# A change to a kernel

A Trainium2 kernel in raw Bass. Each change is traced through the code before it is run; then its result is given, and at the end why.

## The inputs

The reference program's inputs, by name, type and shape:

~~~text
L0_attn_hidden_states: float32 [4, 256, 512]
L0_attn_q_codes: int32 [512, 4096]
L0_attn_q_scales: float32 [4, 4096]
L0_attn_k_codes: int32 [512, 1024]
L0_attn_k_scales: float32 [4, 1024]
L0_attn_v_codes: int32 [512, 1024]
L0_attn_v_scales: float32 [4, 1024]
L0_attn_o_codes: int32 [4096, 512]
L0_attn_o_scales: float32 [32, 512]
L0_ffn_W_gate: float16 [1792, 512]
L0_ffn_W_up: float16 [1792, 512]
L0_ffn_W_down: float16 [512, 1792]
~~~

## The kernel

This version passes the check below. Parts that the changes do not touch are left out, as marked.

~~~python
from contextlib import ExitStack
import concourse.bass as bass
from concourse import mybir
F32 = mybir.dt.float32
F32R = mybir.dt.float32r
F16 = mybir.dt.float16
I32 = mybir.dt.int32
ALU = mybir.AluOpType
ACT = mybir.ActivationFunctionType
P = 128
BATCH, SEQ, HID = 4, 256, 512
TOK = BATCH * SEQ
TT = TOK // P
KT = HID // P
NH, NKV = 32, 8
HPG = NH // NKV
FFN = 1792
MT = FFN // P
MH = MT // 2
HALF = 512
NHALF = TOK // HALF
STEPS = 2 * BATCH
UNITS = 1 + HPG
TRI = P + SEQ
SCALE = P ** -0.5
EPS = 1e-5
OFFSET = -8.0
MASKED = -3.0e38
def f(ap):
    return ap.bitcast(F32)
def layer_kernel(nc, x, qc, qs, kc, ks, vc, vs, oc, os_, wg, wu, wd, rope_cos, rope_sin, causal, eye, out):
    v_hi_d = nc.dram_tensor("v_hi_scratch", (NKV, TT, P, P), F32, kind="Internal").ap()
    v_lo_d = nc.dram_tensor("v_lo_scratch", (NKV, TT, P, P), F32, kind="Internal").ap()
    with ExitStack() as whole:
        def sem(name):
            return whole.enter_context(nc.semaphore(name))
# ... lines 37 to 40 left out
        ps_unit = [bank(f"ps_unit{i}") for i in range(2)]
        ps_s = [bank(f"ps_s{i}") for i in range(2)]
        ps_t = [bank(f"ps_t{i}") for i in range(2)]
        ps_pv = bank("ps_pv")
        ps_o = bank("ps_o")
        acc = sb("acc", [P, TT, HID], F32)
        xn_hi = sb("xn_hi", [P, KT, TOK], F32R)
# ... lines 48 to 53 stand in the diff
        ln = sb("ln", [P, 6, TT], F32)
        maxs = sb("maxs", [P, 2, 4], F32)
        nmax = sb("nmax", [P, 2, 4], F32)
# ... lines 57 to 63 stand in the diff
        d_kw, d_qw, d_oc, d_os = sem("d_kw"), sem("d_qw"), sem("d_oc"), sem("d_os")
        d_gu, d_wd = sem("d_gu"), sem("d_wd")
        d_out = sem("d_out")
        ln_bn, ln_mv, ln_var, ln_sqrt, ln_chain = sem("ln_bn"), sem("ln_mv"), sem("ln_var"), sem("ln_sqrt"), sem("ln_chain")
        ln_xn, ln_t, ln_hi, ln_lo = sem("ln_xn"), sem("ln_t"), sem("ln_hi"), sem("ln_lo")
        vw_prod, vw_hi, vw_lo = sem("vw_prod"), sem("vw_hi"), sem("vw_lo")
        v_mm, v_hi, v_lo = sem("v_mm"), sem("v_hi"), sem("v_lo")
        w_prod, w_hi, w_lo = sem("w_prod"), sem("w_hi"), sem("w_lo")
        o_prod, o_hi, o_lo_p, o_lo_v = sem("o_prod"), sem("o_hi"), sem("o_lo_p"), sem("o_lo_v")
        u_mm, u_swap, u_cos, u_sin, u_rot, u_hi, u_lo = (sem(n) for n in ("u_mm", "u_swap", "u_cos", "u_sin", "u_rot", "u_hi", "u_lo"))
        s_mm, s_max, s_neg, s_exp, s_inv, s_nrm = (sem(n) for n in ("s_mm", "s_max", "s_neg", "s_exp", "s_inv", "s_nrm"))
        s_seen = sem("s_seen")
        t_mm, t_hi, t_lo = sem("t_mm"), sem("t_hi"), sem("t_lo")
        pv_mm, pv_hi, pv_lo = sem("pv_mm"), sem("pv_hi"), sem("pv_lo")
        o_mm, o_add = sem("o_mm"), sem("o_add")
        f_wcast, f_gu, f_sg, f_h, f_hi, f_lo, f_dcast, f_dn, f_add = (
            sem(n) for n in ("f_wcast", "f_gu", "f_sg", "f_h", "f_hi", "f_lo", "f_dcast", "f_dn", "f_add"))
# ... lines 81 to 86 left out
        def after_unit(g, half, w):
            return 2 * UNITS * g + (UNITS * half + w + 1)
        def after_weight(g, w):
            return UNITS * g + (w + 1)
        def after_out(g, b, i):
            return TT * g + (2 * b + i + 1)
# ... lines 93 to 105 left out
        def earlier(g):
            return not (isinstance(g, int) and g == 0)
        q_codes = sb("q_codes", [P, HPG, KT, P], I32)
        q_scale = sb("q_scale", [P, HPG, KT, P], F32)
        o_codes = sb("o_codes", [P, HPG, HID], I32)
        o_scale = sb("o_scale", [P, HPG, HID], F32)
        gate_16 = [b.bitcast(F16)[:, 0:MH * KT * P].rearrange("p (m k c) -> p m k c", m=MH, k=KT)
# ... lines 113 to 135 stand in the diff
            dve.wait_ge(ln_chain, k + 2)
            dve.tensor_tensor(b, a, v, ALU.mult).then_inc(ln_chain, 1)
            dve.wait_ge(ln_chain, k + 3)
            dve.tensor_scalar(c, b, -0.5, 1.5, ALU.mult, ALU.add).then_inc(ln_chain, 1)
# ... lines 140 to 175 stand in the diff
            return sb(name, shape, dt, attn_scope)
        k_codes = sba("k_codes", [P, KT, P], I32)
        k_scale = sba("k_scale", [P, KT, P], F32)
        wq_hi = sba("wq_hi", [P, HPG, KT, P], F32R)
        wq_lo = sba("wq_lo", [P, HPG, KT, P], F32R)
        wk_hi = sba("wk_hi", [P, KT, P], F32R)
        wk_lo = sba("wk_lo", [P, KT, P], F32R)
        wo_hi = sba("wo_hi", [P, HPG, HID], F32R)
        wo_lo = sba("wo_lo", [P, HPG, HID], F32R)
        cos_sb = sba("cos_sb", [P, SEQ], F32)
        sin_sb = sba("sin_sb", [P, SEQ], F32)
        mask = sba("mask", [P, SEQ], F32)
        q_hi = sba("q_hi", [P, HPG, NHALF, HALF], F32R)
        q_lo = sba("q_lo", [P, HPG, NHALF, HALF], F32R)
        k_hi = sba("k_hi", [P, NHALF, HALF], F32R)
        k_lo = sba("k_lo", [P, NHALF, HALF], F32R)
        vg_hi = sba("vg_hi", [P, TT, P], F32R)
        vg_lo = sba("vg_lo", [P, TT, P], F32R)
        prob = [sba(f"prob{i}", [P, 2, TRI], F32) for i in range(2)]
        pt_hi = sba("pt_hi", [P, 2, TRI], F32R)
# ... lines 196 to 205 stand in the diff
                return k_codes[:], k_scale[:], wk_hi[:], wk_lo[:]
            return q_codes[:, w - 1], q_scale[:, w - 1], wq_hi[:, w - 1], wq_lo[:, w - 1]
        def u_bufs(half, w):
            if w == 0:
                return k_hi[:, half, :], k_lo[:, half, :]
            return q_hi[:, w - 1, half, :], q_lo[:, w - 1, half, :]
# ... lines 212 to 214 left out
            return ap.rearrange("p (a s) -> p a s", a=2)
        def unit_slot(half, w):
            return (UNITS * half + w) % 2
# ... lines 218 to 233 stand in the diff
                                 ks[bass.ds(g, 1)].rearrange("g n -> (g n)").partition_broadcast(P)).then_inc(d_kw, 16)
                    sp.dma_start(q_codes[:], qc[bass.ds(g, 1)].rearrange("g p h k d -> (g p) h k d")).then_inc(d_qw, 16)
                    sp.dma_start(q_scale[:].rearrange("p h k d -> p (h k d)"),
                                 qs[bass.ds(g, 1)].rearrange("g n -> (g n)").partition_broadcast(P)).then_inc(d_qw, 16)
                def load_oc(g):
                    sp.dma_start(o_codes[:], oc[bass.ds(g, 1)].rearrange("g p h n -> (g p) h n")).then_inc(d_oc, 16)
                def load_os(g):
                    sp.dma_start(o_scale[:].rearrange("p h n -> p (h n)"),
                                 os_[bass.ds(g, 1)].rearrange("g n -> (g n)").partition_broadcast(P)).then_inc(d_os, 16)
                def load_v(g, b):
# ... lines 244 to 264 stand in the diff
                        load_kq(g + 1)
                        sp.wait_ge(o_prod, HPG * g + HPG)
                        load_oc(g + 1)
                    if not first:
                        sp.wait_ge(pv_mm, after_step(g, 0) - 1)
                        load_v(g, BATCH - 1)
                    if not last:
                        sp.wait_ge(o_lo_p, 2 * g + 2)
                        sp.wait_ge(o_lo_v, 2 * g + 2)
                        load_os(g + 1)
                        for b in range(BATCH - 1):
                            sp.wait_ge(pv_mm, after_step(g, 2 * b + 1))
# ... lines 277 to 286 left out
            def _(act):
                def copy(out, in_):
                    return act.activation(out, in_, ACT.Copy)
                def unit_swap(g, half, w):
                    n = unit_slot(half, w)
                    act.wait_ge(u_mm, after_unit(g, half, w))
                    if earlier(g) or half or w >= 2:
                        act.wait_ge(u_lo, after_unit(g, half, w) - 2)
                    copy(rot[n][0:64, :], ps_unit[n][64:128, :]).then_inc(u_swap, 1)
                    copy(rot[n][64:128, :], ps_unit[n][0:64, :]).then_inc(u_swap, 1)
                def unit_hi(g, half, w):
                    hi, _ = u_bufs(half, w)
# ... lines 299 to 304 stand in the diff
                    act.wait_ge(w_prod, after_weight(g, w))
# ... lines 306 to 327 stand in the diff
                        if (not first or s >= 2) and s - 2 < STEPS:
                            act.wait_ge(pv_mm, after_step(g, s - 2))
# ... lines 330 to 335 stand in the diff
                                if not first or s >= 2:
                                    act.wait_ge(pv_mm, after_step(g, s - 2))
                                copy(pt_hi[:, j, :], ps_t[j][:, 0:TRI]).then_inc(t_hi, 1)
                        if s < STEPS:
# ... lines 340 to 346 left out
                        for dg, half, w in pending:
                            unit_hi(g + dg, half, w)
                        pending = units_of(s, last)
                        for w in weights_of(s, last):
# ... lines 351 to 360 stand in the diff
                        for dg, half, w in pending:
                            unit_swap(g + dg, half, w)
                groups(act, body)
            @block.vector
            def _(dve):
                def lo_part(out, full, hi):
                    return dve.tensor_tensor(out, full, f(hi), ALU.subtract)
                def product(codes, scale):
                    return dve.scalar_tensor_tensor(out=scale, in0=codes, scalar=OFFSET, in1=scale, op0=ALU.add, op1=ALU.mult)
                def weight_prod(g, w):
                    codes, scale, _, _ = w_bufs(w)
                    dve.wait_ge(d_kw if w == 0 else d_qw, 32 * (g + 1))
                    product(codes, scale).then_inc(w_prod, 1)
                def out_prod(g, h):
                    dve.wait_ge(d_oc, 16 * (g + 1))
                    dve.wait_ge(d_os, 16 * (g + 1))
                    product(o_codes[:, h, :], o_scale[:, h, :]).then_inc(o_prod, 1)
                def unit_rotate(g, half, w):
                    n = unit_slot(half, w)
                    dve.wait_ge(u_swap, 2 * after_unit(g, half, w))
                    if earlier(g) or half or w:
                        dve.wait_ge(u_rot, after_unit(g, half, w) - 1)
                    dve.tensor_tensor(two(rot_a[:]), two(ps_unit[n][:]), twice(cos_sb), ALU.mult).then_inc(u_cos, 1)
# ... lines 384 to 406 stand in the diff
                    dve.tensor_tensor(tile, tile, ps_o[:], ALU.add).then_inc(o_add, 1)
                def body(g, first, last):
                    pending = [] if first else [(0, 0, UNITS - 1)]
                    for s in range(STEPS + (3 if last else 0)):
                        out_now = s % 2 == 0 and (not first or s >= 4)
                        if out_now:
                            add_out(g, s // 2 - 2, 0)
                        if (not first or s >= 2) and s - 2 < STEPS:
# ... lines 415 to 420 stand in the diff
                                    dve.wait_ge(t_mm, after_head(g, s - 2, j))
                                dve.wait_ge(s_mm, after_head(g, s, j))
                                dve.sem_inc(s_seen, 1)
                                for i in range(2):
                                    c = 2 * j + i
                                    dve.tensor_tensor_reduce(
                                        out=prob[s % 2][:, j, cols[i]], in0=ps_s[j][:, cols[i]],
                                        in1=mask[:, P:SEQ] if i == 0 else mask[:], scale=1.0, scalar=-3.4e38,
                                        op0=ALU.add, op1=ALU.max, accum_out=maxs[:, s % 2, c:c + 1]).then_inc(s_max, 1)
                            for j in range(2):
                                dve.wait_ge(s_max, after_tile(g, s, j, 1))
                                dve.tensor_scalar(nmax[:, s % 2, 2 * j:2 * j + 2], maxs[:, s % 2, 2 * j:2 * j + 2],
                                                  -SCALE, None, ALU.mult).then_inc(s_neg, 1)
# ... lines 434 to 448 left out
                        if s < STEPS:
# ... lines 450 to 452 left out
                            for j in range(2):
                                dve.wait_ge(s_inv, after_head(g, s, j))
                                for i in range(2):
                                    p = prob[s % 2][:, j, cols[i]]
                                    c = 2 * j + i
# ... lines 458 to 463 stand in the diff
                        pending = units[-1:]
                groups(dve, body)
            @block.gpsimd
            def _(pool):
                def lo_part(out, full, hi):
                    return pool.tensor_tensor(out, full, f(hi), ALU.subtract)
                def unit_sin(g, half, w):
                    n = unit_slot(half, w)
                    pool.wait_ge(u_swap, 2 * after_unit(g, half, w))
                    pool.tensor_tensor(two(rot[n][:]), two(rot[n][:]), twice(sin_sb), ALU.mult).then_inc(u_sin, 1)
                def unit_lo(g, half, w):
                    hi, lo = u_bufs(half, w)
                    pool.wait_ge(u_hi, after_unit(g, half, w))
                    lo_part(lo, rot[unit_slot(half, w)][:], hi).then_inc(u_lo, 1)
                def weight_lo(g, w):
# ... lines 479 to 493 stand in the diff
                        for dg, half, w in pending:
                            unit_lo(g + dg, half, w)
                        pending = units_of(s, last)
                        for w in weights_of(s, last):
                            weight_lo(g + 1, w)
                        if s == 2:
                            for h in (0, 1):
                                pool.wait_ge(o_hi, HPG * g + h + 1)
                                lo_part(wo_lo[:, h, :], o_scale[:, h, :], wo_hi[:, h, :]).then_inc(o_lo_p, 1)
# ... lines 503 to 506 left out
            def _(pe):
                def three(out, a_hi, a_lo, b_hi, b_lo, first, last):
                    pe.matmul(out, a_hi, b_hi, start=first, stop=False)
                    pe.matmul(out, a_hi, b_lo, start=False, stop=False)
                    return pe.matmul(out, a_lo, b_hi, start=False, stop=last)
                def project(g, half, w):
                    _, _, hi, lo = w_bufs(w)
                    n = unit_slot(half, w)
# ... lines 515 to 543 stand in the diff
                        pe.wait_ge(o_add, after_out(g, b, i) - 1)
                    gw = g if b >= 0 else g - 1
                    for h in range(HPG):
# ... lines 547 to 551 left out
                        mm = three(ps_o[:], at_hi[:, b % 2, h, q], at_lo[:, b % 2, h, q], wo_hi[:, h, :], wo_lo[:, h, :],
                                   h == 0, h == HPG - 1)
                    mm.then_inc(o_mm, 1)
# ... lines 555 to 575 left out
                def values(g, s, first):
# ... lines 577 to 581 left out
                    for n in range(2):
# ... lines 583 to 586 left out
                        mm = three(out, vg_hi[:, 2 * b + n, :], vg_lo[:, 2 * b + n, :],
                                   pt_hi[:, :, kcols], pt_lo[:, :, kcols], n == 0, n == 1)
                    mm.then_inc(pv_mm, 1)
                def body(g, first, last):
                    for s in range(STEPS + (3 if last else 0)):
# ... lines 592 to 600 left out
                        for dg, half, w in units_of(s, last):
                            project(g + dg, half, w)
                        if (not first or s >= 1) and s - 1 < STEPS:
                            if s == 0:
                                values(g - 1, STEPS - 1, False)
                            else:
# ... lines 607 to 612 stand in the diff
        wd_16 = sb("wd_16", [P, MT, HID], F16)
        wd_32 = sb("wd_32", [P, MT, HID], F32R)
        h_hi = sb("h_hi", [P, MT, HALF], F32R)
        h_lo = sb("h_lo", [P, MT, HALF], F32R)
        sg = [sb(f"sg{i}", [P, HALF], F32) for i in range(2)]
        hh = [sb(f"hh{i}", [P, HALF], F32) for i in range(2)]
        ps_gate, ps_up, ps_dn = ps_unit, ps_s, ps_t
        TH = TT // NHALF
        with nc.Block() as block:
# ... lines 622 to 716 stand in the diff
    import numpy as np
    import concourse.bacc as bacc
    from concourse.bass_utils import run_bass_kernel_spmd
# ... lines 720 to 722 left out
    q_c = halves(a["q_codes"]).reshape(KT, P, NKV, HPG, P).transpose(2, 1, 3, 0, 4)
# ... lines 724 to 737 left out
    mask = np.zeros((P, SEQ), np.float32)
# ... lines 739 to 751 left out
~~~

## The check

Each version is built for the chip and then run in the instruction-level simulator with its race detector on. The run must end, and the outputs must be finite and agree with the reference within bounds. A version can fail by a data race, a semaphore race, a deadlock, NaN or inf, wrong values, a read of memory that it has not written, or a refusal by the build. The simulator fills memory that was never written with NaN and refuses most reads of bytes that still belong to an earlier tile. The race detector takes semaphore waits and drains, with what follows from them, as order. Queue order serves between TensorE's matmuls and transposes, except in the row-tile case below; on another engine it does not order a compute instruction's write after an earlier compute instruction's read, whatever the distance. It also counts as data races, when nothing orders them, two engines on one PSUM bank and 32-partition quadrant, reads included; two matmuls from different row tiles of one tiling mode into one bank and quadrant; and two Pool instructions in which different Q7 cores both read or both write the same 16 partitions, the cores being counted from each operand's start partition. A wait on an engine's compute instruction covers its earlier compute instructions. Most reads of SBUF or PSUM bytes last written under another tensor's name are refused, padding included.

## Change 1, to the kernel above

~~~diff
--- before.py
+++ after.py
@@ -48,6 +48,7 @@
         xn_lo = sb("xn_lo", [P, KT, TOK], F32R)
         rot = [sb(f"rot{i}", [P, HALF], F32) for i in range(2)]
         rot_a = sb("rot_a", [P, HALF], F32)
+        rows_2 = [r[:] for r in rot]
         ident = sb("ident", [P, P], F32)
         bn = sb("bn", [P, TT, 6], F32)
         mv = sb("mv", [P, TT, 2], F32)
@@ -57,7 +58,7 @@
         rsum = sb("rsum", [P, 2, 4], F32)
         rinv = sb("rinv", [P, 2, 4], F32)
         d_x = [sem(f"d_x{t}") for t in range(TT)]
-        d_const = sem("d_const")
+        d_id, d_const = sem("d_id"), sem("d_const")
         d_vw = [sem(f"d_vw{c}") for c in range(2)]
         d_vout = [sem(f"d_vout{i}") for i in range(4)]
         d_vin = [sem(f"d_vin{b}") for b in range(BATCH)]
@@ -113,23 +114,31 @@
                    for b in (q_codes[:].rearrange("p h k d -> p (h k d)"), q_scale[:].rearrange("p h k d -> p (h k d)"))]
         up_16 = [b.bitcast(F16)[:, 0:MH * KT * P].rearrange("p (m k c) -> p m k c", m=MH, k=KT)
                  for b in (o_codes[:].rearrange("p h n -> p (h n)"), o_scale[:].rearrange("p h n -> p (h n)"))]
-        def layernorm_dve(dve, n):
+        TP = TT // 2
+        def tiles(part):
+            return range(TP * part, TP * part + TP)
+        def stats_dve(dve, n, part):
             def aggregate(t):
                 dve.wait_ge(ln_bn, TT * n + t + 1)
                 dve.bn_aggr(mv[:, t, :], bn[:, t, :]).then_inc(ln_mv, 1)
-            for t in range(TT):
+            for t in tiles(part):
                 if n == 0:
                     dve.wait_ge(d_x[t], 16)
                 dve.bn_stats(bn[:, t, :], acc[:, t, :]).then_inc(ln_bn, 1)
-                if t >= 1:
+                if t > TP * part:
                     aggregate(t - 1)
-            aggregate(TT - 1)
-            dve.wait_ge(ln_mv, TT * n + TT)
-            dve.tensor_scalar(ln[:, 0, :], mv[:, :, 1], EPS, None, ALU.add).then_inc(ln_var, 1)
-        def rstd_dve(dve, n):
-            v, root, y, a, b, c = (ln[:, i, :] for i in range(6))
-            k = 5 * n
-            dve.wait_ge(ln_sqrt, n + 1)
+            aggregate(TP * part + TP - 1)
+            dve.wait_ge(ln_mv, TT * n + TP * part + TP)
+            dve.tensor_scalar(ln[:, 0, TP * part:TP * part + TP], mv[:, TP * part:TP * part + TP, 1], EPS, None,
+                              ALU.add).then_inc(ln_var, 1)
+        def sqrt_act(act, n, part):
+            act.wait_ge(ln_var, 2 * n + part + 1)
+            own = slice(TP * part, TP * part + TP)
+            act.activation(ln[:, 1, own], ln[:, 0, own], ACT.Sqrt).then_inc(ln_sqrt, 1)
+        def rstd_dve(dve, n, part):
+            v, root, y, a, b, c = (ln[:, i, TP * part:TP * part + TP] for i in range(6))
+            k = 5 * (2 * n + part)
+            dve.wait_ge(ln_sqrt, 2 * n + part + 1)
             dve.reciprocal(y, root).then_inc(ln_chain, 1)
             dve.wait_ge(ln_chain, k + 1)
             dve.tensor_tensor(a, y, y, ALU.mult).then_inc(ln_chain, 1)
@@ -140,36 +149,31 @@
             dve.wait_ge(ln_chain, k + 4)
             dve.tensor_tensor(a, y, c, ALU.mult).then_inc(ln_chain, 1)
             dve.wait_ge(ln_chain, k + 5)
-        def layernorm_act(act, n):
-            act.wait_ge(ln_var, n + 1)
-            act.activation(ln[:, 1, :], ln[:, 0, :], ACT.Sqrt).then_inc(ln_sqrt, 1)
-        def xn_dve(dve, n):
-            def normalise(t):
-                if t >= 2:
-                    dve.wait_ge(ln_t, TT * n + t - 1)
-                dve.tensor_scalar(rot[t % 2][:], acc[:, t, :], mv[:, t, 0:1], ln[:, 3, t:t + 1],
-                                  ALU.subtract, ALU.mult).then_inc(ln_xn, 1)
-            normalise(0)
-            normalise(1)
-            for t in range(TT):
+        def normalise_dve(dve, n, t, rows):
+            if t % TP >= 2:
+                dve.wait_ge(ln_t, TT * n + t - 1)
+            dve.tensor_scalar(rows[t % 2], acc[:, t, :], mv[:, t, 0:1], ln[:, 3, t:t + 1],
+                              ALU.subtract, ALU.mult).then_inc(ln_xn, 1)
+        def xn_lo_dve(dve, n, part, rows, banks):
+            for t in tiles(part):
                 dve.wait_ge(ln_hi, TT * n + t + 1)
                 hi, lo = xn_hi[:, :, t * P:(t + 1) * P], xn_lo[:, :, t * P:(t + 1) * P]
-                dve.tensor_tensor(lo, ps_t[t % 2][:].rearrange("p (k c) -> p k c", k=KT), f(hi),
+                dve.tensor_tensor(lo, banks[t % 2][:].rearrange("p (k c) -> p k c", k=KT), f(hi),
                                   ALU.subtract).then_inc(ln_lo, 1)
-                if t + 2 < TT:
-                    normalise(t + 2)
-        def xn_act(act, n):
-            for t in range(TT):
+                if t % TP + 2 < TP:
+                    normalise_dve(dve, n, t + 2, rows)
+        def xn_hi_act(act, n, part, banks):
+            for t in tiles(part):
                 act.wait_ge(ln_t, TT * n + t + 1)
-                act.activation(xn_hi[:, :, t * P:(t + 1) * P], ps_t[t % 2][:].rearrange("p (k c) -> p k c", k=KT),
+                act.activation(xn_hi[:, :, t * P:(t + 1) * P], banks[t % 2][:].rearrange("p (k c) -> p k c", k=KT),
                                ACT.Copy).then_inc(ln_hi, 1)
-        def xn_pe(pe, n):
-            for t in range(TT):
+        def xn_pe(pe, n, part, rows, banks):
+            for t in tiles(part):
                 pe.wait_ge(ln_xn, TT * n + t + 1)
-                if t >= 2:
+                if n or t >= 2:
                     pe.wait_ge(ln_lo, TT * n + t - 1)
                 for k in range(KT):
-                    last = pe.transpose(ps_t[t % 2][:, k * P:(k + 1) * P], rot[t % 2][:, k * P:(k + 1) * P], ident[:])
+                    last = pe.transpose(banks[t % 2][:, k * P:(k + 1) * P], rows[t % 2][:, k * P:(k + 1) * P], ident[:])
                 last.then_inc(ln_t, 1)
         attn_scope = whole.enter_context(ExitStack())
         def sba(name, shape, dt):
@@ -196,10 +200,15 @@
         pt_lo = sba("pt_lo", [P, 2, TRI], F32R)
         at_hi = sba("at_hi", [P, 2, HPG, SEQ], F32R)
         at_lo = sba("at_lo", [P, 2, HPG, SEQ], F32R)
-        vw_codes = [q_codes[:].rearrange("p h k d -> p (h k d)"), o_codes[:].rearrange("p h n -> p (h n)")]
-        vw_prods = [q_scale[:].rearrange("p h k d -> p (h k d)"), o_scale[:].rearrange("p h n -> p (h n)")]
-        vw_hi_sb = [wq_hi[:].rearrange("p h k d -> p (h k d)"), at_hi[:].rearrange("p b h n -> p (b h n)")]
-        vw_lo_sb = [wq_lo[:].rearrange("p h k d -> p (h k d)"), at_lo[:].rearrange("p b h n -> p (b h n)")]
+        vw_codes = [o_codes[:].rearrange("p h n -> p (h n)"), q_codes[:].rearrange("p h k d -> p (h k d)")]
+        vw_prods = [o_scale[:].rearrange("p h n -> p (h n)"), q_scale[:].rearrange("p h k d -> p (h k d)")]
+        vw_hi_sb = [at_hi[:].rearrange("p b h n -> p (b h n)"), wo_hi[:].rearrange("p h n -> p (h n)")]
+        vw_lo_sb = [at_lo[:].rearrange("p b h n -> p (b h n)"), wo_lo[:].rearrange("p h n -> p (h n)")]
+        v_out_hi = [q_hi[:, i, 1, :] for i in range(4)]
+        v_out_lo = [q_lo[:, i, 1, :] for i in range(4)]
+        rows_1 = [p[:].rearrange("p j c -> p (j c)")[:, 0:HID] for p in prob]
+        def vw_cols(k):
+            return slice(k * HALF, (k + 1) * HALF)
         cols = [slice(0, P), slice(P, TRI)]
         def w_bufs(w):
             if w == 0:
@@ -218,16 +227,9 @@
         with nc.Block() as block:
             @block.sync
             def _(sp):
-                for t in range(TT):
-                    sp.dma_start(acc[:, t, :], x[t]).then_inc(d_x[t], 16)
-                    if t == 1:
-                        sp.dma_start(ident[:], eye).then_inc(d_const, 16)
-                        sp.dma_start(vw_codes[0], vc[0]).then_inc(d_vw[0], 16)
-                        sp.dma_start(vw_prods[0], vs[0].partition_broadcast(P)).then_inc(d_vw[0], 16)
-                for dst, src in ((cos_sb, rope_cos), (sin_sb, rope_sin), (mask, causal)):
-                    sp.dma_start(dst[:], src).then_inc(d_const, 16)
-                sp.dma_start(vw_codes[1], vc[1]).then_inc(d_vw[1], 16)
-                sp.dma_start(vw_prods[1], vs[1].partition_broadcast(P)).then_inc(d_vw[1], 16)
+                def load_x(part):
+                    for t in tiles(part):
+                        sp.dma_start(acc[:, t, :], x[t]).then_inc(d_x[t], 16)
                 def load_kq(g):
                     sp.dma_start(k_codes[:], kc[bass.ds(g, 1)].rearrange("g p k d -> (g p) k d")).then_inc(d_kw, 16)
                     sp.dma_start(k_scale[:].rearrange("p k d -> p (k d)"),
@@ -244,21 +246,34 @@
                     for dst, src in ((vg_hi, v_hi_d), (vg_lo, v_lo_d)):
                         sp.dma_start(f(dst[:, 2 * b:2 * b + 2, :]),
                                      src[bass.ds(g, 1), 2 * b:2 * b + 2].rearrange("g t p d -> p (g t) d")).then_inc(d_vin[b], 16)
-                sp.wait_ge(vw_lo, 1)
+                def load_vw(c):
+                    sp.dma_start(vw_codes[c], vc[c]).then_inc(d_vw[c], 16)
+                    sp.dma_start(vw_prods[c], vs[c].partition_broadcast(P)).then_inc(d_vw[c], 16)
+                load_x(0)
+                sp.dma_start(ident[:], eye).then_inc(d_id, 16)
                 load_kq(0)
-                sp.wait_ge(vw_lo, 2)
+                load_x(1)
+                for dst, src in ((cos_sb, rope_cos), (sin_sb, rope_sin), (mask, causal)):
+                    sp.dma_start(dst[:], src).then_inc(d_const, 16)
+                load_vw(0)
+                sp.wait_ge(w_lo, UNITS)
+                load_vw(1)
+                sp.wait_ge(vw_lo, KT)
                 load_oc(0)
                 load_os(0)
                 for n in range(2 * TT):
                     c, t = n // TT, n % TT
+                    if n == TT:
+                        for i in range(4):
+                            sp.wait_ge(d_vout[i], 32 * 2)
+                        for b in range(BATCH):
+                            load_v(0, b)
                     sp.wait_ge(v_lo, n + 1)
-                    for src, dst in ((wo_hi, v_hi_d), (wo_lo, v_lo_d)):
+                    for src, dst in ((v_out_hi, v_hi_d), (v_out_lo, v_lo_d)):
                         sp.dma_start(dst[4 * c:4 * c + 4, t].rearrange("g p d -> p g d"),
-                                     f(src[:, n % 4, :]).rearrange("p (g d) -> p g d", g=4)).then_inc(d_vout[n % 4], 16)
+                                     f(src[n % 4]).rearrange("p (g d) -> p g d", g=4)).then_inc(d_vout[n % 4], 16)
                 for i in range(4):
                     sp.wait_ge(d_vout[i], 32 * 4)
-                for b in range(BATCH):
-                    load_v(0, b)
                 def body(g, first, last):
                     if not last:
                         sp.wait_ge(w_lo, after_weight(g, UNITS - 1))
@@ -299,6 +314,8 @@
                     act.wait_ge(u_rot, after_unit(g, half, w))
                     if earlier(g):
                         act.wait_ge(s_mm, after_head(g - 1, 4 * half + 3, 1))
+                    elif half and w:
+                        act.wait_ge(d_vout[w - 1], 32 * 4)
                     copy(hi, rot[unit_slot(half, w)][:]).then_inc(u_hi, 1)
                 def weight_hi(g, w):
                     _, prod, hi, _ = w_bufs(w)
@@ -306,22 +323,30 @@
                     if earlier(g):
                         act.wait_ge(u_mm, after_unit(g - 1, 1, w))
                     copy(hi, prod).then_inc(w_hi, 1)
-                layernorm_act(act, 0)
-                act.wait_ge(vw_prod, 1)
-                copy(vw_hi_sb[0], vw_prods[0]).then_inc(vw_hi, 1)
-                xn_act(act, 0)
-                act.wait_ge(vw_prod, 2)
-                copy(vw_hi_sb[1], vw_prods[1]).then_inc(vw_hi, 1)
+                def v_weights_hi(c):
+                    for k in range(KT):
+                        act.wait_ge(vw_prod, KT * c + k + 1)
+                        copy(vw_hi_sb[c][:, vw_cols(k)], vw_prods[c][:, vw_cols(k)]).then_inc(vw_hi, 1)
+                sqrt_act(act, 0, 0)
+                weight_hi(0, 0)
+                xn_hi_act(act, 0, 0, ps_t)
+                for w in range(1, UNITS):
+                    weight_hi(0, w)
+                sqrt_act(act, 0, 1)
+                unit_swap(0, 0, 0)
+                unit_hi(0, 0, 0)
+                xn_hi_act(act, 0, 1, ps_t)
+                for w in range(1, UNITS):
+                    unit_swap(0, 0, w)
+                    unit_hi(0, 0, w)
+                    if w == 1:
+                        v_weights_hi(0)
+                v_weights_hi(1)
                 for n in range(2 * TT):
                     act.wait_ge(v_mm, n + 1)
                     if n >= 4:
                         act.wait_ge(d_vout[n % 4], 32 * (n // 4))
-                    copy(wo_hi[:, n % 4, :], ps_unit[n % 2][:]).then_inc(v_hi, 1)
-                    if n >= TT and n < TT + UNITS:
-                        weight_hi(0, n - TT)
-                for w in range(UNITS):
-                    unit_swap(0, 0, w)
-                    unit_hi(0, 0, w)
+                    copy(v_out_hi[n % 4], ps_unit[n % 2][:]).then_inc(v_hi, 1)
                 def body(g, first, last):
                     pending = [] if first else [(0, 0, UNITS - 1)]
                     for s in range(STEPS + (3 if last else 0)):
@@ -330,6 +355,10 @@
                             if not first or s >= 6:
                                 act.wait_ge(o_mm, after_out(g, (s - 2) // 2 - 2, 1))
                             copy(at_hi[:, ((s - 2) // 2) % 2, 2 * (s % 2):2 * (s % 2) + 2, :], two(ps_pv[:])).then_inc(pv_hi, 1)
+                        if last and s == STEPS:
+                            sqrt_act(act, 1, 0)
+                        if last and s == STEPS + 1:
+                            xn_hi_act(act, 1, 0, ps_unit)
                         if (not first or s >= 1) and s - 1 < STEPS:
                             for j in range(2):
                                 act.wait_ge(t_mm, after_head(g, s - 1, j))
@@ -351,10 +380,7 @@
                             weight_hi(g + 1, w)
                         if s == 2:
                             act.wait_ge(o_prod, HPG * g + HPG)
-                            if first:
-                                for i in range(4):
-                                    act.wait_ge(d_vout[i], 32 * 4)
-                            else:
+                            if not first:
                                 act.wait_ge(o_mm, after_out(g - 1, BATCH - 1, 1))
                             for h in range(HPG):
                                 copy(wo_hi[:, h, :], o_scale[:, h, :]).then_inc(o_hi, 1)
@@ -384,23 +410,35 @@
                     dve.wait_ge(u_cos, after_unit(g, half, w))
                     dve.wait_ge(u_sin, after_unit(g, half, w))
                     dve.tensor_tensor(rot[n][:], rot_a[:], rot[n][:], ALU.add).then_inc(u_rot, 1)
-                layernorm_dve(dve, 0)
-                dve.wait_ge(d_vw[0], 32)
-                product(vw_codes[0], vw_prods[0]).then_inc(vw_prod, 1)
-                rstd_dve(dve, 0)
-                xn_dve(dve, 0)
-                dve.wait_ge(d_vw[1], 32)
-                product(vw_codes[1], vw_prods[1]).then_inc(vw_prod, 1)
+                def v_weights(c):
+                    dve.wait_ge(d_vw[c], 32)
+                    for k in range(KT):
+                        product(vw_codes[c][:, vw_cols(k)], vw_prods[c][:, vw_cols(k)]).then_inc(vw_prod, 1)
+                def rows_then_xn(part):
+                    for t in (0, 1):
+                        normalise_dve(dve, 0, TP * part + t, rows_1)
+                    xn_lo_dve(dve, 0, part, rows_1, ps_t)
+                stats_dve(dve, 0, 0)
+                weight_prod(0, 0)
+                rstd_dve(dve, 0, 0)
+                rows_then_xn(0)
+                for w in range(1, UNITS):
+                    weight_prod(0, w)
+                stats_dve(dve, 0, 1)
+                rstd_dve(dve, 0, 1)
+                dve.wait_ge(d_const, 3 * 16)
+                unit_rotate(0, 0, 0)
+                rows_then_xn(1)
+                for w in range(1, UNITS):
+                    unit_rotate(0, 0, w)
+                    if w == 1:
+                        v_weights(0)
+                v_weights(1)
                 for n in range(2 * TT):
                     dve.wait_ge(v_hi, n + 1)
-                    lo_part(wo_lo[:, n % 4, :], ps_unit[n % 2][:], wo_hi[:, n % 4, :]).then_inc(v_lo, 1)
-                    if n < UNITS:
-                        weight_prod(0, n)
+                    lo_part(v_out_lo[n % 4], ps_unit[n % 2][:], v_out_hi[n % 4]).then_inc(v_lo, 1)
                 for h in range(HPG):
                     out_prod(0, h)
-                dve.wait_ge(d_const, 4 * 16)
-                for w in range(UNITS):
-                    unit_rotate(0, 0, w)
                 def add_out(g, b, i):
                     dve.wait_ge(o_mm, after_out(g, b, i))
                     tile = acc[:, (2 * b + i) % TT, :]
@@ -415,6 +453,8 @@
                             dve.wait_ge(pv_hi, after_step(g, s - 2))
                             at = ((s - 2) // 2) % 2, slice(2 * (s % 2), 2 * (s % 2) + 2)
                             lo_part(at_lo[:, at[0], at[1], :], two(ps_pv[:]), at_hi[:, at[0], at[1], :]).then_inc(pv_lo, 1)
+                        if last and s == STEPS + 1:
+                            xn_lo_dve(dve, 1, 0, rows_2, ps_unit)
                         if s < STEPS:
                             for j in range(2):
                                 if not first or s >= 2:
@@ -458,6 +498,14 @@
                                     dve.tensor_scalar(p, p, rinv[:, s % 2, c:c + 1], None, ALU.mult).then_inc(s_nrm, 1)
                         if out_now:
                             add_out(g, s // 2 - 2, 1)
+                        if last and s == STEPS - 1:
+                            dve.wait_ge(o_add, after_out(g, 1, 1))
+                            stats_dve(dve, 1, 0)
+                        if last and s == STEPS:
+                            rstd_dve(dve, 1, 0)
+                            dve.wait_ge(u_lo, after_unit(g, 1, UNITS - 1))
+                            for t in (0, 1):
+                                normalise_dve(dve, 1, t, rows_2)
                         units = units_of(s, last)
                         for dg, half, w in units[:-1]:
                             unit_rotate(g + dg, half, w)
@@ -479,15 +527,24 @@
                     _, prod, hi, lo = w_bufs(w)
                     pool.wait_ge(w_hi, after_weight(g, w))
                     lo_part(lo, prod, hi).then_inc(w_lo, 1)
-                for c in range(2):
-                    pool.wait_ge(vw_hi, c + 1)
-                    lo_part(vw_lo_sb[c], vw_prods[c], vw_hi_sb[c]).then_inc(vw_lo, 1)
-                for w in range(UNITS):
-                    weight_lo(0, w)
-                pool.wait_ge(d_const, 4 * 16)
-                for w in range(UNITS):
+                def v_weights_lo(c):
+                    for k in range(KT):
+                        pool.wait_ge(vw_hi, KT * c + k + 1)
+                        lo_part(vw_lo_sb[c][:, vw_cols(k)], vw_prods[c][:, vw_cols(k)], vw_hi_sb[c][:, vw_cols(k)]).then_inc(vw_lo, 1)
+                weight_lo(0, 0)
+                weight_lo(0, 1)
+                weight_lo(0, 2)
+                pool.wait_ge(d_const, 3 * 16)
+                unit_sin(0, 0, 0)
+                weight_lo(0, 3)
+                unit_lo(0, 0, 0)
+                weight_lo(0, 4)
+                for w in range(1, UNITS):
                     unit_sin(0, 0, w)
                     unit_lo(0, 0, w)
+                    if w == 1:
+                        v_weights_lo(0)
+                v_weights_lo(1)
                 def body(g, first, last):
                     pending = [] if first else [(0, 0, UNITS - 1)]
                     for s in range(STEPS):
@@ -515,29 +572,36 @@
                     pe.wait_ge(w_lo, after_weight(g, w))
                     if earlier(g) or half or w >= 2:
                         pe.wait_ge(u_cos, after_unit(g, half, w) - 2)
-                    else:
-                        pe.wait_ge(v_lo, 2 * TT - 1 + w)
+                    if not earlier(g) and half and w < 2:
+                        pe.wait_ge(v_lo, 2 * TT)
                     for k in range(KT):
                         tokens = slice(half * HALF, (half + 1) * HALF)
                         mm = three(ps_unit[n][:], hi[:, k, :], lo[:, k, :], xn_hi[:, k, tokens], xn_lo[:, k, tokens],
                                    k == 0, k == KT - 1)
                     mm.then_inc(u_mm, 1)
-                pe.wait_ge(d_const, 4 * 16)
-                xn_pe(pe, 0)
+                pe.wait_ge(d_id, 16)
+                xn_pe(pe, 0, 0, rows_1, ps_t)
+                pe.wait_ge(ln_lo, TP)
+                project(0, 0, 0)
+                project(0, 0, 1)
+                xn_pe(pe, 0, 1, rows_1, ps_t)
+                for w in range(2, UNITS):
+                    project(0, 0, w)
                 for n in range(2 * TT):
                     c, t = n // TT, n % TT
                     if c == 0:
                         pe.wait_ge(ln_lo, t + 1)
-                    pe.wait_ge(vw_lo, c + 1)
-                    if n >= 2:
+                    if n < 2:
+                        pe.wait_ge(u_cos, UNITS - n)
+                    else:
                         pe.wait_ge(v_lo, n - 1)
                     for k in range(KT):
-                        tok, wc = slice(t * P, (t + 1) * P), slice(k * HALF, (k + 1) * HALF)
+                        if t == 0:
+                            pe.wait_ge(vw_lo, KT * c + k + 1)
+                        tok, wc = slice(t * P, (t + 1) * P), vw_cols(k)
                         mm = three(ps_unit[n % 2][:], xn_hi[:, k, tok], xn_lo[:, k, tok],
                                    vw_hi_sb[c][:, wc], vw_lo_sb[c][:, wc], k == 0, k == KT - 1)
                     mm.then_inc(v_mm, 1)
-                for w in range(UNITS):
-                    project(0, 0, w)
                 def output(g, b, i):
                     pe.wait_ge(pv_lo, after_step(g, 2 * b + 1))
                     if not (isinstance(g, int) and g == 0 and b == 0 and i == 0):
@@ -607,6 +671,8 @@
                                 values(g, s - 1, first)
                         if s % 2 == 1 and (not first or s >= 3) and s - 3 < STEPS:
                             output(g, (s - 3) // 2, 0)
+                        if last and s == STEPS + 1:
+                            xn_pe(pe, 1, 0, rows_2, ps_unit)
                 groups(pe, body)
         attn_scope.close()
         gu_w = [sb(f"gu_w{i}", [P, 2, KT, P], F32R) for i in range(2)]
@@ -622,95 +688,108 @@
             @block.sync
             def _(sp):
                 sp.dma_start(wd_16[:], wd).then_inc(d_wd, 16)
-                with sp.Fori(0, NHALF) as hf:
-                    for i in range(TH):
-                        sp.wait_ge(f_add, TH * hf + (i + 2))
-                        sp.dma_start(out[bass.ds(TH * hf + i, 1)].rearrange("t p n -> (t p) n"),
-                                     acc[:, bass.ds(TH * hf + i, 1), :].rearrange("p t n -> p (t n)")).then_inc(d_out, 16)
+                for t in range(TT):
+                    sp.wait_ge(f_add, t + 1)
+                    sp.dma_start(out[t], acc[:, t, :]).then_inc(d_out, 16)
                 sp.wait_ge(d_out, 16 * TT)
             @block.scalar
             def _(act):
-                layernorm_act(act, 1)
-                xn_act(act, 1)
-                with act.Fori(0, NHALF) as hf:
-                    def hidden_hi(m):
-                        act.wait_ge(f_h, MT * hf + (m + 1))
-                        if m == 0:
-                            act.wait_ge(f_dn, TH * hf + 1)
-                        act.activation(h_hi[:, m, :], hh[m % 2][:], ACT.Copy).then_inc(f_hi, 1)
-                    for m in range(MT):
-                        act.wait_ge(f_gu, 2 * MT * hf + (2 * m + 1))
-                        if m >= 2:
-                            act.wait_ge(f_h, MT * hf + (m - 1))
-                        act.activation(sg[m % 2][:], ps_gate[m % 2][:], ACT.Silu).then_inc(f_sg, 1)
-                        if m >= 1:
-                            hidden_hi(m - 1)
-                    hidden_hi(MT - 1)
+                def hidden_hi(n):
+                    act.wait_ge(f_h, n + 1)
+                    if n == MT:
+                        act.wait_ge(f_dn, TP)
+                    act.activation(h_hi[:, n % MT, :], hh[n % 2][:], ACT.Copy).then_inc(f_hi, 1)
+                sqrt_act(act, 1, 1)
+                for n in range(NHALF * MT):
+                    if n == MT:
+                        hidden_hi(n - 1)
+                    act.wait_ge(f_gu, 2 * n + 1)
+                    if n >= 2:
+                        act.wait_ge(f_h, n - 1)
+                    act.activation(sg[n % 2][:], ps_gate[n % 2][:], ACT.Silu).then_inc(f_sg, 1)
+                    if n >= 1 and n != MT:
+                        hidden_hi(n - 1)
+                    if n == 1:
+                        xn_hi_act(act, 1, 1, ps_t)
+                hidden_hi(NHALF * MT - 1)
             @block.vector
             def _(dve):
                 dve.wait_ge(o_add, TT * NKV)
-                layernorm_dve(dve, 1)
-                rstd_dve(dve, 1)
-                xn_dve(dve, 1)
-                dve.wait_ge(d_gu, 4 * 16)
-                dve.sem_inc(f_add, 1)
-                with dve.Fori(0, NHALF) as hf:
-                    def cast(m):
-                        if m >= 2:
-                            dve.wait_ge(f_gu, 2 * MT * hf + (2 * m - 2))
-                        for n, w16 in enumerate((gate_16, up_16)):
-                            dve.tensor_copy(gu_w[m % 2][:, n], w16[m // MH][:, m % MH]).then_inc(f_wcast, 1)
-                    def hidden(m):
-                        dve.wait_ge(f_sg, MT * hf + (m + 1))
-                        dve.wait_ge(f_gu, 2 * MT * hf + (2 * m + 2))
-                        if m >= 2:
-                            dve.wait_ge(f_lo, MT * hf + (m - 1))
-                        dve.tensor_tensor(hh[m % 2][:], sg[m % 2][:], ps_up[m % 2][:], ALU.mult).then_inc(f_h, 1)
-                    def hidden_lo(m):
-                        dve.wait_ge(f_hi, MT * hf + (m + 1))
-                        dve.tensor_tensor(h_lo[:, m, :], hh[m % 2][:], f(h_hi[:, m, :]), ALU.subtract).then_inc(f_lo, 1)
-                    cast(0)
-                    for m in range(MT):
-                        if m + 1 < MT:
-                            cast(m + 1)
-                        hidden(m)
-                        if m >= 1:
-                            hidden_lo(m - 1)
-                    hidden_lo(MT - 1)
-                    for i in range(TH):
-                        dve.wait_ge(f_dn, TH * hf + (i + 2))
-                        tile = acc[:, bass.ds(TH * hf + i, 1), :].rearrange("p t n -> p (t n)")
-                        dve.tensor_tensor(tile, tile, ps_dn[i % 2][:], ALU.add).then_inc(f_add, 1)
+                stats_dve(dve, 1, 1)
+                rstd_dve(dve, 1, 1)
+                for t in (TP, TP + 1):
+                    normalise_dve(dve, 1, t, rows_2)
+                def hidden(n):
+                    dve.wait_ge(f_sg, n + 1)
+                    dve.wait_ge(f_gu, 2 * n + 2)
+                    if n >= 2:
+                        dve.wait_ge(f_lo, n - 1)
+                    dve.tensor_tensor(hh[n % 2][:], sg[n % 2][:], ps_up[n % 2][:], ALU.mult).then_inc(f_h, 1)
+                def hidden_lo(n):
+                    dve.wait_ge(f_hi, n + 1)
+                    dve.tensor_tensor(h_lo[:, n % MT, :], hh[n % 2][:], f(h_hi[:, n % MT, :]), ALU.subtract).then_inc(f_lo, 1)
+                def down_add(t):
+                    dve.wait_ge(f_dn, t + 1)
+                    dve.tensor_tensor(acc[:, t, :], acc[:, t, :], ps_dn[t % 2][:], ALU.add).then_inc(f_add, 1)
+                for n in range(NHALF * MT):
+                    if n == MT:
+                        hidden_lo(n - 1)
+                        for t in range(TP):
+                            down_add(t)
+                    hidden(n)
+                    if n >= 1 and n != MT:
+                        hidden_lo(n - 1)
+                    if n == 1:
+                        xn_lo_dve(dve, 1, 1, rows_2, ps_t)
+                hidden_lo(NHALF * MT - 1)
+                for t in range(TP, TT):
+                    down_add(t)
             @block.gpsimd
             def _(pool):
-                pool.wait_ge(d_wd, 16)
-                for m in range(MT):
-                    pool.tensor_scalar(wd_32[:, m, :], wd_16[:, m, :], 1.0, 1.0, ALU.mult, ALU.mult).then_inc(f_dcast, 1)
+                def cast(out, in_):
+                    return pool.tensor_scalar(out, in_, 1.0, 1.0, ALU.mult, ALU.mult)
+                pool.wait_ge(d_gu, 4 * 16)
+                for n in range(NHALF * MT):
+                    m = n % MT
+                    if n >= 2:
+                        pool.wait_ge(f_gu, 2 * n - 2)
+                    for a, w16 in enumerate((gate_16, up_16)):
+                        cast(gu_w[n % 2][:, a], w16[m // MH][:, m % MH]).then_inc(f_wcast, 1)
+                    if n < MT:
+                        if n == 0:
+                            pool.wait_ge(d_wd, 16)
+                        cast(wd_32[:, m, :], wd_16[:, m, :]).then_inc(f_dcast, 1)
             @block.tensor
             def _(pe):
-                xn_pe(pe, 1)
-                pe.wait_ge(ln_lo, 2 * TT)
-                pe.sem_inc(f_dn, 1)
-                with pe.Fori(0, NHALF) as hf:
-                    for m in range(MT):
-                        for n, banks in enumerate((ps_gate, ps_up)):
-                            pe.wait_ge(f_wcast, 2 * MT * hf + (2 * m + n + 1))
-                            if m >= 2:
-                                pe.wait_ge(f_h, MT * hf + (m - 1))
-                            for k in range(KT):
-                                for part in (xn_hi, xn_lo):
-                                    mm = pe.matmul(banks[m % 2][:], gu_w[m % 2][:, n, k, :],
-                                                   part[:, k, bass.ds(hf * HALF, HALF)],
-                                                   start=(k == 0 and part is xn_hi), stop=(k == KT - 1 and part is xn_lo))
-                            mm.then_inc(f_gu, 1)
+                for n in range(NHALF * MT):
+                    hf = n // MT
+                    for a, banks in enumerate((ps_gate, ps_up)):
+                        pe.wait_ge(f_wcast, 2 * n + a + 1)
+                        if n == 0:
+                            pe.wait_ge(ln_lo, TT + TP)
+                        if n == MT:
+                            pe.wait_ge(ln_lo, 2 * TT)
+                        if n >= 2:
+                            pe.wait_ge(f_h, n - 1)
+                        for k in range(KT):
+                            for part in (xn_hi, xn_lo):
+                                mm = pe.matmul(banks[n % 2][:], gu_w[n % 2][:, a, k, :],
+                                               part[:, k, hf * HALF:(hf + 1) * HALF],
+                                               start=(k == 0 and part is xn_hi), stop=(k == KT - 1 and part is xn_lo))
+                        mm.then_inc(f_gu, 1)
+                    if n == 1:
+                        xn_pe(pe, 1, 1, rows_2, ps_t)
+                    if n % MT < MT - 1:
+                        continue
                     pe.wait_ge(f_dcast, MT)
-                    for i in range(TH):
-                        pe.wait_ge(f_add, TH * hf + max(i, 1))
+                    for t in tiles(hf):
+                        if t >= 2:
+                            pe.wait_ge(f_add, t - 1)
                         for m in range(MT):
-                            if i == 0:
-                                pe.wait_ge(f_lo, MT * hf + (m + 1))
+                            if t == TP * hf:
+                                pe.wait_ge(f_lo, MT * hf + m + 1)
                             for part in (h_hi, h_lo):
-                                mm = pe.matmul(ps_dn[i % 2][:], part[:, m, i * P:(i + 1) * P], wd_32[:, m, :],
+                                mm = pe.matmul(ps_dn[t % 2][:], part[:, m, (t % TP) * P:(t % TP + 1) * P], wd_32[:, m, :],
                                                start=(m == 0 and part is h_hi), stop=(m == MT - 1 and part is h_lo))
                         mm.then_inc(f_dn, 1)
 def kernel(**inputs):
~~~

### Trace

1. Hunks in order.
- `rows_2` views `rot`. A new semaphore `d_id` is split from `d_const`.
- Layernorm helpers take `part` (TP=4 tiles), `rows` and `banks`, and the counts become `2*n+part`.
- V weights: c=0 uses `o_codes`/`o_scale`/`at_*`, c=1 uses `q_codes`/`q_scale`/`wo_*`. V output staging moves to `q_hi[:, i, 1, :]` and `q_lo`. `rows_1` views `prob`.
- SP: new load order, with `load_v(0, b)` at n==8.
- ACT, DVE, Pool, PE: a new prologue order, and a wait on `d_vout[w-1]` in `unit_hi`.
- Last body: stats at s=7, sqrt/rstd/normalise at s=8, transposes through `ps_unit` at s=9.
- FFN: loops unrolled to n in 0..27, casts moved to Pool, layernorm part 1 after n==1, down projection per tile.

2. Layernorm counters. `ln_bn` and `ln_mv` run to 8 for n=0 and 16 for n=1. Part 0 waits `ln_mv` 4 and part 1 waits 8, then 12 and 16. `ln_var` and `ln_sqrt` take values 1, 2, 3, 4 in the order (0,0), (0,1), (1,0), (1,1). `ln_chain` bases are 0, 5, 10, 15, with five increments each. Every engine visits the four parts in that order, so the counts match.

3. Are rows and banks reused safely? `normalise_dve` for t=2 waits `ln_t` 1 and for t=3 waits 2. For t=4 there is no wait (t % TP is 0), but the DVE has already passed `ln_hi` 4, which follows `ln_t` 4, so rows[0] was read. On PE, t=2 waits `ln_lo` 1, and t=4 waits 3, which is the read of bank 0 at t=2. With n=1, t=4 waits 11.
DVE rewrites of `bn`, `mv` and `ln` for n=1 follow reads of n=0 on the same queue, and queue order does not serve there. The `ln_mv`, `ln_chain`, `ln_sqrt` and `ln_hi` waits each come after a completed chain through those reads.

4. Constants. PE needs only `ident`: `pe.wait_ge(d_id, 16)`. DVE and Pool wait `3 * 16` on `d_const`, exactly cos, sin and mask. The Trainium skill's DMA page says only the full increment means landed; 48 is the full sum of three.

5. Prologue progress.
- PE: transposes 0..3, `ln_lo` 4, project 0 (`w_lo` 1), project 1 (`w_lo` 2), transposes 4..7, project 2..4.
- Pool: weight_lo 0, 1, 2 need `w_hi` 3. ACT gives `w_hi` 1 before and 2..5 after `xn_hi_act`, fed by DVE `weight_prod(0, w)` after part 0.
- ACT then does sqrt(0,1), fed by DVE stats(1), and swap(0) from `u_mm` 1. Pool sin(0) gives `u_sin` 1, DVE rotates to `u_rot` 1, ACT does hi(0). DVE normalises 4 and 5, which PE awaits as `ln_xn` 5 and 6.

Can Pool's weight_lo 3 hold something up? It needs `w_hi` 4, issued by ACT before swap(0). No cycle.

6. Bank reuse among units. Project w=2 waits `u_cos` 1, w=3 waits 2, w=4 waits 3. DVE reaches rotate(1) after `rows_then_xn(1)`, whose transposes precede project 2 on PE. In the w==1 trip all three engines insert the c=0 weights in the same place, and `d_vw[0]` needs only `load_vw(0)`, issued with no wait beyond earlier DMAs. Fine.

7. Staging overwrites. `load_vw(1)` writes `q_codes`/`q_scale` after `sp.wait_ge(w_lo, UNITS)`. `w_lo` 5 follows `w_hi` 5 and `w_prod` 5, so the DVE, ACT and Pool accesses are finished. `load_oc(0)`/`load_os(0)` wait `vw_lo` 4, the last Pool read of `o_scale` for c=0; DVE and ACT precede it.
The body's `load_kq(1)` waits only `w_lo` 5, already true. Does it hit unread c=1 weights? SP first waits `d_vout[i]` 128, which needs `v_lo` 16, hence `v_mm` 16 and `vw_lo` 8. Ordered.

8. V matmuls. n=0 writes `ps_unit[0]`, last holding unit 4, and waits `u_cos` 5. n=1 writes `ps_unit[1]`, last holding unit 3, and waits 4. DVE's cos follows `u_swap`, so ACT's reads are covered. n=2 waits `v_lo` 1; n=15 waits 14. At t==0, `vw_lo` goes 1..4, then 5..8 at n=8. Shapes: `at_hi` has 2*4*256=2048 columns, `wo_hi` 4*512=2048, and `vw_cols(3)` ends at 2048.
After that, project(0,1,0) uses slot 5%2=1 and project(0,1,1) slot 0; both wait `v_lo` 16.

9. V staging and the removed `d_vout` wait. n=4 writes slot 0 after `d_vout[0]` 32; n=15 writes slot 3 after 96. DVE's low part follows `v_hi`. `wo_hi` is no longer a DMA source, so the wait removed at s==2 protected nothing there now; its new readers are Pool's low part of the c=1 weights and V matmuls of c=1. ACT has passed `v_mm` 16 before the body, and Pool's `wo_lo` write follows `o_hi`.
The duty moved to `q_hi` half 1: `act.wait_ge(d_vout[w - 1], 32 * 4)` uses index w-1, the slot's own index in `q_hi[:, w - 1, half, :]`. Pool writes `q_lo` after `u_hi`. K at w=0 is not aliased.

10. Early V read. At n==8 each `d_vout` has received two rounds of two DMAs, 64, and the wait is 64. Group 0's eight tiles, written by c=0, are in DRAM; later writes go to groups 4..7. SP issues round three only after this wait, so no stray increments can fill it.

11. `prob` as rows. `rows_1` is [P,512] inside 768 columns, F32 as `rot` was. The first attention write into `prob[0]` comes after DVE passed `ln_hi` 8, so PE's transposes are complete. `ps_t` is released by `ln_lo` 8, awaited at n=7.

12. Last body. At s=6 `add_out(g, 1, 0)` and `add_out(g, 1, 1)` finish tiles 2 and 3; s=7 waits `o_add` at 8g+4 and reads tiles 0..3 only. ACT's sqrt at s=8 waits `ln_var` 3, issued at DVE s=7. DVE at s=8 then waits `ln_sqrt` 3 and `u_lo` for the final unit, whose half was needed by batch 2 scores. That releases `rot` and `ps_unit`.
At s=9, PE does output(g,3,0), needing `pv_lo` of step 7, which DVE issues before `xn_lo_dve`; ACT likewise copies `pv_hi` first. Then `ln_xn` 9 and 10 are present. PE lines 592–600 are not shown; the printed outputs give no cycle. The writes to `xn_hi` columns 0..511 follow every projection in PE order through `ln_t`.

13. FFN start. Gate n=0 writes `ps_unit[0]` after `ln_lo` 12, the last part 0 read. Pool casts gate/up weights (F16 to F32R, SBUF only) after `d_gu` 64; n=2 waits `f_gu` 2, n=27 waits 52, both the count when n-2 ended. The gate loads are in lines not shown. The scratch reuse of closed attention space already had no wait of its own for `wd_16` by SP; what ends the first Block is not visible, but the earlier `wd_32` write relied on it too. Does the new Pool wait ask less? `gu_w` sits at the start of the region, over key and query weights whose last projection ended before `u_lo` 80. DVE layernorm work passed that before the tail, though Pool's own tie is `u_lo`, which Pool itself raised after the corresponding `u_mm`. That orders PE's reads before Pool's write.

14. FFN layernorm part 1. PE after n=1, ACT after hidden_hi(0), DVE after hidden_lo(0). DVE normalised 4 and 5 before hidden(0). hidden_hi(0) needs `f_h` 1, and hidden_lo(0) needs `f_hi` 1. Tile 6 waits `ln_t` 13; PE has transposed tile 4. No cycle. It uses `ps_t`, while gate/up use `ps_unit` and `ps_s`.

15. Down projection. After n=13, PE waits `f_lo` 1..14; DVE at n==14 does hidden_lo(13) before adding, and ACT does hidden_hi(13) before waiting `f_gu` 29. Tile t=2 waits `f_add` 1, t=4 waits 3, t=7 waits 6. ACT's `h_hi` slot 0 rewrite waits `f_dn` 4; DVE has passed `f_dn` 4 before `h_lo`. `hh` at n=15 waits `f_lo` 14, which precedes hidden_lo(14). The second half's gate and up matmuls need `ln_lo` 16 at n=14 for their `xn_hi` and `xn_lo` columns. `f_dcast` 14 comes by Pool trip 13, needing `f_gu` 24 only. Output DMA t waits `f_add` t+1.

16. Weighing. No fault is found on the printed lines. The riskiest new access is V staging in `q_hi`/`q_lo` half 1, closed by `act.wait_ge(d_vout[w - 1], 32 * 4)`; next is `rot` reuse in the last group, closed by the `u_lo` wait. The unseen PE tail and Block end leave some doubt. The forecast is that the version passes.

Verdict before the run: it passes the check (chance of passing: 83 in 100).

### Result

The version passed the check.

## Why change 1 passed

A near version deadlocked:

~~~text
DeadlockException: Deadlock detected!
simulate(): machine quiescent with 57 timeline(s) still parked — deadlock:
  core 0 I-4822: parked on SemWait { wait: SyncWait { sync_type: semaphore, id: 179, ant_name: Some("f_add"), wait_mode: sem_ge_imm, wait_value: Some(1), wait_reg: None }, receive_overhead_ns: 0 }
  core 0 I-4917: parked on SemWait { wait: SyncWait { sync_type: semaphore, id: 172, ant_name: Some("f_gu"), wait_mode: sem_ge_imm, wait_value: Some(29), wait_reg: None }, receive_overhead_ns: 4 }
[cut]
~~~

From that version to this one:

~~~diff
--- before.py
+++ after.py
@@ -702,9 +702,11 @@
                 sqrt_act(act, 1, 1)
                 for n in range(NHALF * MT):
+                    if n == MT:
+                        hidden_hi(n - 1)
                     act.wait_ge(f_gu, 2 * n + 1)
                     if n >= 2:
                         act.wait_ge(f_h, n - 1)
                     act.activation(sg[n % 2][:], ps_gate[n % 2][:], ACT.Silu).then_inc(f_sg, 1)
-                    if n >= 1:
+                    if n >= 1 and n != MT:
                         hidden_hi(n - 1)
                     if n == 1:
~~~

The place most likely to break was the join of the two FFN halves, n = 13 to n = 14. PE follows n = 13 with the down projection, whose first tile waits `f_lo` up to `MT * hf + m + 1` = 14. `f_lo` 14 needs `hidden_lo(13)`, which waits `f_hi` 14, the increment of ACT's `hidden_hi(13)`. PE issues the gate matmuls of n = 14, whose last increment makes `f_gu` 29, only after that projection. ACT must therefore run `hidden_hi(13)` before its wait on 2 * 14 + 1 = 29. `if n == MT: hidden_hi(n - 1)` does that, and `n != MT` keeps it from running twice.

The near version called `hidden_hi(13)` only after the `f_gu` wait and the Silu. Its message shows an instruction parked on `f_gu` 29, which is ACT's wait at n = 14. The one parked on `f_add` 1 is likely SP's first output wait, since PE would be held earlier, on `f_lo` 14. The cycle is ACT, PE, DVE, ACT.

The rule comes from the code and the message: an engine must issue what releases its peer before its own wait on what that peer issues afterwards. Order on a chip was not run.

The trace in hindsight. Step 15 decided it: it places `hidden_hi(13)` on ACT before the wait for `f_gu` 29, exactly the order that the near version lacked, and `hidden_lo(13)` before DVE's adds. It did not spell out the cycle that the other order makes. Step 12 rested on the left-out PE lines ("give no cycle"). Step 13 assumed where the allocator puts `gu_w`, what ends the first Block and the unseen gate loads. The pass settles, for the simulator only, that those places hold no race or deadlock that it reports.

To carry over. When a software-pipelined loop is unrolled across a phase boundary, check that each engine's delayed last step of the old phase is issued before its first wait on the new phase, wherever the peer drains the old phase first.
